# A change to a kernel

A Trainium2 kernel in raw Bass. Each change is traced through the code before it is run; then its result is given, and at the end why.

## The inputs

From the reference program:

~~~python
kernel_name = 'mk_flamingo_gated_d1_seqx_r8_024e00'
~~~

The reference program's inputs, by name, type and shape:

~~~text
x: float32 [32, 56, 128]
ctx_1024: float32 [32, 1500, 128]
g_xattn: float32 [1]
g_ffn: float32 [1]
L0_xattn_Wq: float32 [128, 1024]
L0_xattn_Wk: float32 [128, 1024]
L0_xattn_Wv: float32 [128, 1024]
L0_xattn_Wo: float32 [1024, 128]
L0_ffn_gamma1: float32 [128]
L0_ffn_Wq: float32 [128, 128]
L0_ffn_bq: float32 [128]
L0_ffn_Wdown: float32 [128, 64]
L0_ffn_bdown: float32 [64]
L0_ffn_Wup: float32 [64, 256]
L0_ffn_bup: float32 [256]
L0_ffn_Wo: float32 [128, 128]
L0_ffn_bo: float32 [128]
L0_ffn_gamma2: float32 [128]
L0_ffn_Wg: float32 [128, 8]
L0_ffn_bg: float32 [8]
L0_ffn_We: float32 [8, 128, 128]
~~~

## The kernel

This version passes the check below. Parts that the changes do not touch are left out, as marked.

~~~python
from contextlib import ExitStack
import numpy as np
import concourse.bass as bass
from concourse import mybir
ALU = mybir.AluOpType
ACT = mybir.ActivationFunctionType
AX = mybir.AxisListType
F32 = mybir.dt.float32
BF16 = mybir.dt.bfloat16
S = 56
D = 128
NP = 16
G = 64
TG = G + S
T = 2 * S
GT = 2 * T
DK = 64
C = 8
NT = 14
FH = 16
FD = 8
E = 8
L = 64
HP = 6
NC = 2
WARM_UP = 7
HIDE = -1e30
LN_EPS = 1e-5
RMS_EPS = 1e-6
COL_G1, COL_G2, COL_GATES, COL_WQ, COL_WO, COL_WG, COL_BQ, COL_BO, COL_BG, COLS = 0, 1, 2, 4, 132, 260, 268, 396, 524, 532
def first_step(f):
    return (128 * (f + 1) + T - 1) // T
TILE_AT = {first_step(f): f for f in range(NT)}
LAST_STEP = first_step(NT - 1) + 2
def fills_before(s):
    return 12 + 2 * (s - 2) + 2 * min(s - 2, 12)
def build(nc, xp, x_t, ctx2, ctx_t, wq, wk, wv_t, wo, fw, fup, fdn, fwe, out):
    with ExitStack() as stack:
        def sb(name, shape, dt=F32):
            return stack.enter_context(nc.sbuf_tensor(name, shape, dt))
        def two(name, shape, dt=F32):
            return [sb(f"{name}_{i}", shape, dt) for i in range(2)]
        def sem(name):
            return stack.enter_context(nc.semaphore(name))
        ps_a = stack.enter_context(nc.psum_tensor("ps_a", [128, 2, 512], F32))
        ps_b = stack.enter_context(nc.psum_tensor("ps_b", [128, 2, 512], F32))
        ps_c = stack.enter_context(nc.psum_tensor("ps_c", [128, 2, 512], F32))
        ps_e = stack.enter_context(nc.psum_tensor("ps_e", [128, 2, 512], F32))
# ... lines 49 to 56 left out
        xT = sb("xT", [128, NP * T])
        cT = sb("cT", [128, NP * T])
        ctx_sb = sb("ctx_sb", [128, 2 * NP, D])
        wq_sb = sb("wq_sb", [128, C, 128])
        wqc = sb("wqc", [128, C, 128])
        wk_sb = sb("wk_sb", [128, C, 128])
        wvt_sb = sb("wvt_sb", [128, C, D])
        wo_sb = sb("wo_sb", [128, C, D])
        m_sb = sb("m_sb", [128, C, 2, D])
# ... lines 66 to 74 left out
        gates = sb("gates", [128, 2])
        st1 = sb("st1", [128, NP, 6])
        mv1 = sb("mv1", [128, NP, 2])
        ve1 = sb("ve1", [128, NP])
        rstd1 = sb("rstd1", [128, NP])
        qT = two("qT", [128, C, GT])
        kT = two("kT", [128, C, GT])
        nmax = two("nmax", [128, 2, C], BF16)
        probs = two("probs", [128, C, 2, G])
        psums = two("psums", [128, C, 2])
        prinv = two("prinv", [128, C, 2])
        probsT = two("probsT", [128, C, T])
        zT = two("zT", [128, C, 2, T])
        x1T = sb("x1T", [128, NP * T])
        exb = [sb(f"exb_{i}", [128, E + 2, D]) for i in range(3)]
        st2 = two("st2", [128, 6])
# ... lines 91 to 133 left out
        a_full = (s["a0_full"], s["a1_full"])
        stored = (s["stored0"], s["stored1"])
        a_free = (s["a0_free"], s["a1_free"])
        def score_banks(p):
            return ps_c if p == 1 else ps_b
        block = stack.enter_context(nc.Block())
        @block.sync
        def _(sp):
            sp.dma_start(wk_sb[:, 0:4, :], wk[:, 0:512].rearrange("d (c f) -> d c f", c=4)).then_inc(s["wk0_in"], 16)
            sp.dma_start(cT[:, 0:GT], ctx_t[:, 0:GT]).then_inc(s["cT0_in"], 16)
            sp.dma_start(wq_sb[:, 0:4, :], wq[:, 0:512].rearrange("d (c f) -> d c f", c=4)).then_inc(s["wq0_in"], 16)
            sp.dma_start(xp_sb[:, 0:2, :], xp[:, 0:2, :]).then_inc(s["xp0_in"], 16)
            sp.dma_start(wvt_sb[:, :, :], wv_t.rearrange("(c p) d -> p c d", c=C)).then_inc(s["wvt_in"], 16)
            sp.dma_start(wo_sb[:, :, :], wo.rearrange("(c p) f -> p c f", c=C)).then_inc(s["wo_in"], 16)
            sp.dma_start(ctx_sb[:, 0:4, :], ctx2[:, 0:4, :]).then_inc(s["ctx0_in"], 16)
            sp.dma_start(xT[:, GT:], x_t[:, GT:]).then_inc(s["xT_in"], 16)
            sp.dma_start(cT[:, GT:], ctx_t[:, GT:]).then_inc(s["cT_in"], 16)
            sp.dma_start(fw_sb[:, :], fw).then_inc(s["fw_in"], 16)
            sp.dma_start(fup_sb[0:L + 1, :], fup).then_inc(s["fup_in"], 16)
            sp.dma_start(fdn_sb[0:L, :], fdn).then_inc(s["fdn_in"], 16)
            sp.dma_start(xp_sb[:, 2:NP, :], xp[:, 2:NP, :]).then_inc(s["xp_in"], 16)
            sp.dma_start(fwe_sb[:, :, :], fwe.rearrange("e d f -> d e f")).then_inc(s["fwe_in"], 16)
            sp.dma_start(ctx_sb[:, 4:8, :], ctx2[:, 4:8, :]).then_inc(s["ctx1_in"], 16)
            sp.dma_start(ctx_sb[:, 8:16, :], ctx2[:, 8:16, :]).then_inc(s["ctx2_in"], 16)
            sp.dma_start(ctx_sb[:, 16:32, :], ctx2[:, 16:32, :]).then_inc(s["ctx3_in"], 16)
            for f in range(NT):
                sp.wait_ge(s["out_ready"], f + 1)
                sp.dma_start(out[f * 128:(f + 1) * 128, :], out_sb[f % 2][:, :]).then_inc(stored[f % 2], 16)
            for b in range(2):
                sp.wait_ge(stored[b], 8 * NT)
        @block.gpsimd
        def _(pool):
# ... lines 166 to 181 left out
            def row_scales(lo, hi, n):
                pool.wait_ge(s["moments1"], hi)
                nc.gpsimd.tensor_scalar(ve1[:, lo:hi], mv1[:, lo:hi, 1], LN_EPS, float(DK), ALU.add, ALU.mult).then_inc(s["var1"], 1)
                pool.wait_ge(s["var1"], n)
                nc.gpsimd.tensor_tensor(rstd1[:, lo:hi], ve1[:, lo:hi], minus_half[:, lo:hi], ALU.pow).then_inc(s["rstd1_ready"], 1)
            def norm(p):
                pool.wait_ge(s["prinv_ready"], p + 1)
                pr = probs[p % 2]
                nc.gpsimd.tensor_tensor(pr[0:TG, NC:C, :, 0:S], pr[0:TG, NC:C, :, 0:S],
                                        prinv[p % 2][0:TG, NC:C, :].unsqueeze(3).to_broadcast([TG, C - NC, 2, S]),
                                        ALU.mult).then_inc(s["norm_pool"], 1)
# ... lines 193 to 232 left out
            def first_scale(f):
                pool.wait_ge(s["moments2"], f + 1)
                nc.gpsimd.tensor_scalar(ve2[f % 2][:, 0:1], mv2[f % 2][:, 1:2], LN_EPS, 1.0, ALU.add, ALU.mult)
                nc.gpsimd.tensor_scalar(ve2[f % 2][:, 1:2], mv2[f % 2][:, 1:2], 1 + RMS_EPS, LN_EPS * RMS_EPS,
                                        ALU.mult, ALU.add).then_inc(s["var2"], 1)
                pool.wait_ge(s["var2"], f + 1)
                nc.gpsimd.tensor_tensor(rstd2[f % 2][:, :], ve2[f % 2][:, :], minus_half[:, 0:2], ALU.pow).then_inc(s["rstd2_ready"], 1)
# ... lines 240 to 261 left out
        def _(act):
            act.dma_start(wk_sb[:, 4:8, :], wk[:, 512:1024].rearrange("d (c f) -> d c f", c=4)).then_inc(s["wk1_in"], 16)
            act.dma_start(xT[:, 0:GT], x_t[:, 0:GT]).then_inc(s["xT0_in"], 16)
            act.dma_start(wq_sb[:, 4:8, :], wq[:, 512:1024].rearrange("d (c f) -> d c f", c=4)).then_inc(s["wq1_in"], 16)
            act.wait_ge(s["consts"], 1)
            nc.scalar.activation(junk[:, 0:1], minus_half[:, 0:1], ACT.Exp)
            def project(dst, k, n):
                b = 1 - k % 2
                act.wait_ge(a_full[b], n)
                nc.scalar.copy(dst[:, 2 * k:2 * k + 2, :],
                               ps_a[:, b, 0:2 * GT].rearrange("p (c t) -> p c t", c=2)).then_inc(a_free[b], 1)
            def project_last(dst, k, n, ready):
                b = 1 - k % 2
                act.wait_ge(a_full[b], n)
                nc.scalar.copy(dst[:, 2 * k:2 * k + 2, :],
                               ps_a[:, b, 0:2 * GT].rearrange("p (c t) -> p c t", c=2)).then_inc(a_free[b], 1)
                act.wait_ge(a_free[b], n)
                act.sem_inc(s[ready], 1)
            def mixed(p, bt, n):
                z = zT[p % 2]
                for r in range(2):
                    act.wait_ge(a_full[r], n)
                    nc.scalar.copy(z[:, :, r, bt * S:(bt + 1) * S],
                                   ps_a[:, r, 0:C * S].rearrange("p (c q) -> p c q", c=C)).then_inc(a_free[r], 1)
            def exps(p):
                act.wait_ge(s["shifted"], p + 1)
                act.wait_ge(s["rstd1_ready"], 1 if p < 2 else 2)
                nc.scalar.activation(probs[p % 2][0:TG, :, :, 0:S].rearrange("p c r k -> p r c k"),
                                     score_banks(p)[0:TG, :, 0:C * S].rearrange("p r (c k) -> p r c k", c=C), ACT.Exp,
                                     scale=rstd1[0:TG, p:p + 1]).then_inc(s["probs_exp"], 1)
            def turned_probs(p):
                for half, done in enumerate(("p_lo", "p_hi")):
                    act.wait_ge(s[done], p + 1)
                    nc.scalar.copy(
                        probsT[p % 2][:, half * 4:(half + 1) * 4, :].rearrange("p c (b q) -> p c b q", b=2),
                        score_banks(p)[:, half, :].rearrange("p (c b q) -> p c b q", c=4, b=2)[:, :, :, 0:S]).then_inc(s["pT_ready"], 1)
            def x1_copy(f):
                act.wait_ge(s["f1_made"], f + 1)
                if f >= 3:
                    act.wait_ge(s["out_ready"], f - 2)
                nc.scalar.copy(exb[f % 3][:, E + 1, :], ps_e[:, f % 2, 0:D]).then_inc(s["x1_copied"], 1)
            def kv_copy(f):
                act.wait_ge(s["qkv_ready"], f + 1)
                nc.scalar.copy(ps_e[:, f % 2, 2 * D:4 * D], fqkv[f % 2][:, D:3 * D]).then_inc(s["kv_copied"], 1)
            def head_exps(f):
                act.wait_ge(s["lshift_ready"], f + 1)
                nc.scalar.activation(e_sb[f % 2][:, :, :].rearrange("p h g -> p (h g)"), ps_e[:, f % 2, 0:2 * D], ACT.Exp,
                                     scale=float(FD) ** -0.5).then_inc(s["e_ready"], 1)
            def o_copy(f):
                act.wait_ge(s["o_turned"], f + 1)
                nc.scalar.copy(oT[f % 2][:, :], ps_c[:, 0, 0:128]).then_inc(s["oT_ready"], 1)
            def squares(f):
                act.wait_ge(s["x2_ready"], f + 1)
                nc.scalar.activation(junk[:, :], x2[f % 2][:, :], ACT.Square, accum_out=ssq[f % 2][:, :]).then_inc(s["ssq_ready"], 1)
                nc.scalar.activation(exb[f % 3][:, E, :], x2[f % 2][:, :], ACT.Copy, scale=gates[:, 1:2])
            def x2_copy(f):
                act.wait_ge(s["x2_turned"], f + 1)
                nc.scalar.copy(x2T[f % 2][:, :], ps_c[:, 0, 128:256]).then_inc(s["x2T_ready"], 1)
            def gate_exps(f):
                act.wait_ge(s["gmax_ready"], f + 1)
                nc.scalar.activation(gexp[f % 2][:, :], glog[f % 2][:, :], ACT.Exp, bias=gmax[f % 2][:, :],
                                     accum_out=gsum[f % 2][:, :]).then_inc(s["gexp_ready"], 1)
            def experts(f):
                act.wait_ge(s["gate_ready"], f + 1)
                for e in range(E):
                    if e % 4 == 0:
                        act.wait_ge(s["experts_made"], 2 * f + 1 + e // 4)
                    last = nc.scalar.activation(exb[f % 3][:, e, :], ps_c[:, e // 4, (e % 4) * D:(e % 4 + 1) * D],
                                                ACT.Copy, scale=gate[f % 2][:, e:e + 1])
                last.then_inc(s["experts_ready"], 1)
            def project_all(dst, n):
                for k in range(4):
                    b = 1 - k % 2
                    act.wait_ge(a_full[b], n + k // 2)
                    nc.scalar.copy(dst[:, 2 * k:2 * k + 2, :],
                                   ps_a[:, b, 0:2 * GT].rearrange("p (c t) -> p c t", c=2)).then_inc(a_free[b], 1)
            project_all(kT[0], 1)
            act.wait_ge(s["wq_centred"], 1)
            nc.scalar.copy(wqc[:, 0:4, :], ps_e[:, 0, :].rearrange("p (c f) -> p c f", c=4)).then_inc(s["wqc_copied_act"], 1)
            project_all(qT[0], 3)
            exps(0)
            exps(1)
            act.wait_ge(s["fw_in"], 16)
            nc.scalar.activation(gates[:, :], fw_sb[:, COL_GATES:COL_GATES + 2], ACT.Tanh).then_inc(s["gates_ready"], 1)
            project_all(qT[1], 5)
            turned_probs(0)
            mixed(0, 0, 7)
            turned_probs(1)
            mixed(0, 1, 8)
            for k in range(2):
                act.wait_ge(a_full[1 - k], 9)
                nc.scalar.copy(kT[1][:, 2 * k:2 * k + 2, :],
                               ps_a[:, 1 - k, 0:2 * GT].rearrange("p (c t) -> p c t", c=2)).then_inc(a_free[1 - k], 1)
            mixed(1, 0, 10)
            for k in range(2, 4):
                act.wait_ge(a_full[3 - k], 11)
                nc.scalar.copy(kT[1][:, 2 * k:2 * k + 2, :],
                               ps_a[:, 3 - k, 0:2 * GT].rearrange("p (c t) -> p c t", c=2)).then_inc(a_free[3 - k], 1)
            mixed(1, 1, 12)
            for t in range(2, LAST_STEP + 1):
                fa, fb, fc = (TILE_AT.get(t - k) for k in range(3))
                n = fills_before(t)
                more = t // 2 + 1 < NP // 2
                dst = (qT, kT)[t % 2][(t // 2 + 1) % 2]
                if fc is not None:
                    o_copy(fc)
                if t < NP:
                    exps(t)
                if fc is not None:
                    squares(fc)
                    x2_copy(fc)
                if more:
                    project(dst, 0, n + 1)
                    project(dst, 1, n + 1)
                if fb is not None:
                    head_exps(fb)
                if fa is not None:
                    x1_copy(fa)
                if more:
                    project(dst, 2, n + 2)
                    project(dst, 3, n + 2)
                    n += 2
                if fc is not None:
                    gate_exps(fc)
                if t < NP:
                    turned_probs(t)
                    mixed(t, 0, n + 1)
                if fc is not None:
                    experts(fc)
                if fa is not None:
                    kv_copy(fa)
                if t < NP:
                    mixed(t, 1, n + 2)
        @block.vector
        def _(dve):
            for i in range(2):
                nc.vector.memset(probs[i][:, :, :, S:G], 0.0).then_inc(s["pads_zeroed"], 1)
            def rows(lo, hi):
                for p in range(lo, hi):
                    ins = nc.vector.bn_stats(st1[:, p, :], xp_sb[:, p, :])
                return ins
            def score_max(p):
                dve.wait_ge(s["scores_made"], p + 1)
                nc.vector.tensor_reduce(nmax[p % 2][0:TG, :, :], score_banks(p)[0:TG, :, 0:C * S].rearrange("p r (c k) -> p r c k", c=C),
                                        AX.X, ALU.max, negate=True).then_inc(s["nmax_ready"], 1)
            def prob_sums(p):
                dve.wait_ge(s["probs_exp"], p + 1)
                nc.vector.tensor_reduce(psums[p % 2][0:TG, :, :], probs[p % 2][0:TG, :, :, 0:S], AX.X, ALU.add).then_inc(s["psum_ready"], 1)
            def norm(p):
                dve.wait_ge(s["psum_ready"], p + 1)
                nc.vector.reciprocal(prinv[p % 2][0:TG, :, :], psums[p % 2][0:TG, :, :]).then_inc(s["prinv_ready"], 1)
                dve.wait_ge(s["prinv_ready"], p + 1)
                pr = probs[p % 2]
                nc.vector.tensor_tensor(pr[0:TG, 0:NC, :, 0:S], pr[0:TG, 0:NC, :, 0:S],
                                        prinv[p % 2][0:TG, 0:NC, :].unsqueeze(3).to_broadcast([TG, NC, 2, S]),
                                        ALU.mult).then_inc(s["norm_dve"], 1)
            def new_x1(p):
                dve.wait_ge(s["y_made"], p + 1)
                nc.vector.scalar_tensor_tensor(out=x1T[:, p * T:(p + 1) * T], in0=ps_a[:, 0, 0:T], scalar=gates[:, 0:1],
                                               in1=xT[:, p * T:(p + 1) * T], op0=ALU.mult, op1=ALU.add).then_inc(s["x1T_ready"], 1)
            def tile_stats(f):
                dve.wait_ge(s["x1_copied"], f + 1)
                nc.vector.bn_stats(st2[f % 2][:, :], exb[f % 3][:, E + 1, :]).then_inc(s["stats2"], 1)
                dve.wait_ge(s["stats2"], f + 1)
                nc.vector.bn_aggr(mv2[f % 2][:, :], st2[f % 2][:, :]).then_inc(s["moments2"], 1)
            def scaled_qkv(f):
                dve.wait_ge(s["rstd2_ready"], f + 1)
                nc.vector.scalar_tensor_tensor(out=fqkv[f % 2][:, :], in0=ps_e[:, f % 2, D:4 * D], scalar=rstd2[f % 2][:, 1:2],
                                               in1=bias[:, :], op0=ALU.mult, op1=ALU.add).then_inc(s["qkv_ready"], 1)
            def products(f):
                dve.wait_ge(s["kv_copied"], f + 1)
                nc.vector.tensor_tensor(
                    prod1[:, HP:FH, :, :],
                    ps_e[:, f % 2, 2 * D:3 * D].rearrange("p (g d) -> p g d", g=FH).unsqueeze(1).to_broadcast([128, FH - HP, FH, FD]),
                    fqkv[f % 2][:, HP * FD:D].rearrange("p (h d) -> p h d", h=FH - HP).unsqueeze(2).to_broadcast([128, FH - HP, FH, FD]),
                    ALU.mult).then_inc(s["prod1_ready"], 1)
            def logits(f):
                dve.wait_ge(s["prod1_ready"], f + 1)
                dve.wait_ge(s["prod1_pool"], f + 1)
                nc.vector.tensor_reduce(ps_e[:, f % 2, 0:2 * D].rearrange("p (h g) -> p h g", h=FH), prod1[:, :, :, :],
                                        AX.X, ALU.add).then_inc(s["logit_ready"], 1)
            def shifted_logits(f):
                lg = ps_e[:, f % 2, 0:2 * D].rearrange("p (h g) -> p h g", h=FH)
                dve.wait_ge(s["logit_ready"], f + 1)
                nc.vector.tensor_reduce(lmax[f % 2][:, :], lg, AX.X, ALU.max).then_inc(s["lmax_ready"], 1)
                dve.wait_ge(s["lmax_ready"], f + 1)
                nc.vector.tensor_tensor(lg, lg, lmax[f % 2][:, :].unsqueeze(2).to_broadcast([128, FH, FH]),
                                        ALU.subtract).then_inc(s["lshift_ready"], 1)
# ... lines 450 to 467 left out
            def new_x2(f):
                dve.wait_ge(s["o_made"], f + 1)
                dve.wait_ge(s["ub_ready"], f + 1)
                nc.vector.tensor_tensor(x2[f % 2][:, :], ps_c[:, 1, 0:D], ub_sb[f % 2][:, :], ALU.add).then_inc(s["x2_ready"], 1)
            def gate_logits(f):
                dve.wait_ge(s["glog_made"], f + 1)
                dve.wait_ge(s["r2_ready"], f + 1)
                nc.vector.scalar_tensor_tensor(out=glog[f % 2][:, :], in0=ps_c[:, 1, 256:256 + E], scalar=r2[f % 2][:, :],
                                               in1=fw_sb[:, COL_BG:COL_BG + E], op0=ALU.mult, op1=ALU.add).then_inc(s["glog_ready"], 1)
                dve.wait_ge(s["glog_ready"], f + 1)
                nc.vector.tensor_reduce(gmax[f % 2][:, :], glog[f % 2][:, :], AX.X, ALU.max, negate=True).then_inc(s["gmax_ready"], 1)
            def gate_sum(f):
                dve.wait_ge(s["gexp_ready"], f + 1)
                nc.vector.reciprocal(ginv[f % 2][:, :], gsum[f % 2][:, :]).then_inc(s["ginv_ready"], 1)
# ... lines 482 to 491 left out
            for r in range(2):
                dve.wait_ge(s["m_made"], 1 + r)
                nc.vector.tensor_copy(m_sb[:, 0:4, r, :], ps_e[:, r, :].rearrange("p (c f) -> p c f", c=4)).then_inc(s["m_copied"], 1)
            prob_sums(0)
            norm(0)
            prob_sums(1)
            norm(1)
            for r in range(2):
                dve.wait_ge(s["m_made"], 3 + r)
                nc.vector.tensor_copy(m_sb[:, 4:8, r, :], ps_e[:, r, :].rearrange("p (c f) -> p c f", c=4)).then_inc(s["m_copied"], 1)
            dve.wait_ge(s["fup_in"], 16)
            nc.vector.tensor_copy(bdb[0:L + 1, :], fup_sb[0:L + 1, 2 * D:2 * D + 1].to_broadcast([L + 1, 128])).then_inc(s["bdb_ready"], 1)
# ... lines 504 to 508 left out
            dve.wait_ge(s["up_made"], 1)
            nc.vector.tensor_scalar(w1[:, D:3 * D], ps_e[:, 0, 0:2 * D], fw_sb[:, COL_G1:COL_G1 + 1], None, ALU.mult).then_inc(s["w1_ready"], 1)
            dve.wait_ge(s["up_made"], 2)
            nc.vector.tensor_copy(bias[:, D:3 * D], ps_e[:, 1, 0:2 * D]).then_inc(s["bias_copied"], 1)
# ... lines 513 to 517 left out
            for p in range(2, NP):
                ins = nc.vector.bn_aggr(mv1[:, p, :], st1[:, p, :])
            ins.then_inc(s["moments1"], 13)
            dve.wait_ge(s["fwe_in"], 16)
            nc.vector.tensor_scalar(fwe_sb[:, :, :], fwe_sb[:, :, :], fw_sb[:, COL_G2:COL_G2 + 1], None, ALU.mult).then_inc(s["experts_scaled"], 1)
            dve.wait_ge(s["gates_ready"], 1)
            new_x1(0)
            for t in range(2, LAST_STEP + 1):
                fa, fb, fc = (TILE_AT.get(t - k) for k in range(3))
                if fb is not None:
# ... lines 528 to 533 left out
                    new_x2(fc)
                if fb is not None:
                    shifted_logits(fb)
                if t <= NP:
                    new_x1(t - 1)
                if t < NP:
                    prob_sums(t)
                    norm(t)
# ... lines 542 to 555 left out
        def _(pe):
            pe.wait_ge(s["consts"], 2)
            for _n in range(WARM_UP):
                nc.tensor.matmul(ps_b[:, 0, 0:128], ident[:, :], ident[:, :], start=True, stop=True)
            def mm(o, lhsT, rhs, start=True, stop=True):
                return nc.tensor.matmul(o, lhsT, rhs, start=start, stop=stop, skip_group_check=True)
            def project(w, src, g, k, n):
                b = 1 - k % 2
                if n > 1:
                    pe.wait_ge(a_free[b], n - 1)
                for j in range(2):
                    ins = mm(ps_a[:, b, j * GT:(j + 1) * GT], w[:, 2 * k + j, :], src[:, g * GT:(g + 1) * GT])
                ins.then_inc(a_full[b], 1)
            def scores(p):
                banks, q, k, t0 = score_banks(p), qT[p // 2 % 2], kT[p // 2 % 2], p % 2 * T
                if p >= 2:
                    pe.wait_ge(s["pT_ready"], 2 * p)
                for r in range(2):
                    mm(banks[0:TG, r, 0:C * S], ident_b[0:TG, 0:TG], hide_b[0:TG, :, :].rearrange("p c k -> p (c k)"), stop=False)
                for ch in range(C):
                    for bt, r in ((0, 0), (1, 1), (1, 0), (0, 1)):
                        t = slice(t0 + bt * S, t0 + (bt + 1) * S)
                        ins = mm(banks[bt * G:bt * G + S, r, ch * S:(ch + 1) * S], q[r * G:(r + 1) * G, ch, t],
                                 k[r * G:(r + 1) * G, ch, t], start=False, stop=False)
                ins.then_inc(s["scores_made"], 1)
            def shift(p):
                pe.wait_ge(s["nmax_ready"], p + 1)
                for r in range(2):
                    ins = mm(score_banks(p)[0:TG, r, 0:C * S], ident_b[0:TG, 0:TG],
                             nmax[p % 2][0:TG, r, :].unsqueeze(2).to_broadcast([TG, C, S]), start=False)
                ins.then_inc(s["shifted"], 1)
            def turn_probs(p):
                pe.wait_ge(s["norm_dve"], p + 1)
                pe.wait_ge(s["norm_pool"], p + 1)
                for ch in range(C):
                    ins = nc.tensor.transpose(score_banks(p)[:, ch // 4, ch % 4 * 128:ch % 4 * 128 + TG],
                                              probs[p % 2][0:TG, ch, :, :].rearrange("p r k -> p (r k)"), ident[0:TG, 0:TG])
                    if ch % 4 == 3:
                        ins.then_inc(s["p_hi" if ch // 4 else "p_lo"], 1)
            def mix(p, bt, n):
                if bt == 0:
                    pe.wait_ge(s["pT_ready"], 2 * p + 2)
                    if p >= 14:
                        pe.wait_ge(s["x1T_ready"], p)
                for r in range(2):
                    pe.wait_ge(a_free[r], n - 1)
                    mm(ps_a[:, r, 0:C * S], ctx_sb[r * G:r * G + S, 2 * p + bt, :],
                       probsT[p % 2][r * G:r * G + S, :, bt * S:(bt + 1) * S]).then_inc(a_full[r], 1)
            def new_y(p, half, n):
                if half == 0:
                    pe.wait_ge(a_free[1], n)
                    pe.wait_ge(a_free[0], n)
                for h in range(8 * half, 8 * half + 8):
                    ins = mm(ps_a[:, 0, 0:T], m_sb[:, h // 2, h % 2, :], zT[p % 2][:, h // 2, h % 2, :], start=(h == 0), stop=(h == 15))
                if half:
                    ins.then_inc(s["y_made"], 1)
            def first(f):
                if f >= 2:
                    pe.wait_ge(s["prod2_ready"], f - 1)
                mm(ps_e[:, f % 2, :], x1T[:, f * 128:(f + 1) * 128], wx[:, :]).then_inc(s["f1_made"], 1)
            def turn_o(f):
                pe.wait_ge(s["onorm_ready"], f + 1)
                if f > 0:
                    pe.wait_ge(s["experts_ready"], f)
                nc.tensor.transpose(ps_c[:, 0, 0:128], onorm[f % 2][:, :], ident[:, :]).then_inc(s["o_turned"], 1)
            def new_o(f):
                pe.wait_ge(s["oT_ready"], f + 1)
                mm(ps_c[:, 1, 0:D], oT[f % 2][:, :], fw_sb[:, COL_WO:COL_WO + D]).then_inc(s["o_made"], 1)
            def turn_x2(f):
                pe.wait_ge(s["x2_ready"], f + 1)
                nc.tensor.transpose(ps_c[:, 0, 128:256], x2[f % 2][:, :], ident[:, :]).then_inc(s["x2_turned"], 1)
            def gate_logits(f):
                pe.wait_ge(s["x2T_ready"], f + 1)
                mm(ps_c[:, 1, 256:256 + E], x2T[f % 2][:, :], fwg_sb[:, :]).then_inc(s["glog_made"], 1)
            def expert_half(f, n):
                if n == 0:
                    pe.wait_ge(s["glog_ready"], f + 1)
                mm(ps_c[:, n, :], x2T[f % 2][:, :], fwe_sb[:, n * 4:(n + 1) * 4, :].rearrange("p e f -> p (e f)")).then_inc(s["experts_made"], 1)
            def combine(half):
                for c in range(4 * half, 4 * half + 4):
                    for r in range(2):
                        ins = mm(ps_e[:, r, c % 4 * D:(c % 4 + 1) * D], wvt_sb[r * G:(r + 1) * G, c, :], wo_sb[r * G:(r + 1) * G, c, :])
                        if c % 4 == 3:
                            ins.then_inc(s["m_made"], 1)
            pe.wait_ge(s["cT0_in"], 16)
            for k in range(4):
                if k % 2 == 0:
                    pe.wait_ge(s["wk1_in" if k else "wk0_in"], 16)
                project(wk_sb, cT, 0, k, 1 + k // 2)
            pe.wait_ge(s["consts"], 4)
            for n in range(2):
                pe.wait_ge(s["wq1_in" if n else "wq0_in"], 16)
                mm(ps_e[:, n, :], cmat[:, :], wq_sb[:, 4 * n:4 * n + 4, :].rearrange("p c f -> p (c f)")).then_inc(s["wq_centred"], 1)
            pe.wait_ge(s["xT0_in"], 16)
            for k in range(4):
                if k % 2 == 0:
                    pe.wait_ge(s["wqc_copied_dve" if k else "wqc_copied_act"], 1)
                project(wqc, xT, 0, k, 3 + k // 2)
            pe.wait_ge(s["mask_ready"], 1)
            for b in range(2):
                pe.wait_ge(a_free[b], 4)
            scores(0)
            scores(1)
# ... lines 659 to 662 left out
            shift(1)
            pe.wait_ge(s["xT_in"], 16)
            for k in range(4):
                project(wqc, xT, 1, k, 5 + k // 2)
            pe.wait_ge(s["pads_zeroed"], 2)
            turn_probs(0)
            pe.wait_ge(s["m_copied"], 2)
            combine(1)
            pe.wait_ge(s["ctx0_in"], 16)
            mix(0, 0, 7)
            turn_probs(1)
            pe.wait_ge(s["m_copied"], 4)
            pe.wait_ge(s["fdn_in"], 16)
            mm(ps_e[:, 0, 0:2 * D], fdn_sb[0:L, :], fup_sb[0:L, 0:2 * D]).then_inc(s["up_made"], 1)
            pe.wait_ge(s["bdb_ready"], 1)
            mm(ps_e[:, 1, 0:2 * D], bdb[0:L + 1, :], fup_sb[0:L + 1, 0:2 * D]).then_inc(s["up_made"], 1)
            mix(0, 1, 8)
            pe.wait_ge(s["cT_in"], 16)
            project(wk_sb, cT, 1, 0, 9)
            project(wk_sb, cT, 1, 1, 9)
            mix(1, 0, 10)
            pe.wait_ge(s["w1_ready"], 1)
            mm(ps_e[:, 0, 0:3 * D], cmat[:, :], w1[:, :]).then_inc(s["wx_made"], 1)
            project(wk_sb, cT, 1, 2, 11)
            project(wk_sb, cT, 1, 3, 11)
            mix(1, 1, 12)
            new_y(0, 0, 12)
            new_y(0, 1, 12)
            for t in range(2, LAST_STEP + 1):
                fa, fc = TILE_AT.get(t), TILE_AT.get(t - 2)
                n = fills_before(t)
                more = t // 2 + 1 < NP // 2
                w, src = ((wqc, xT), (wk_sb, cT))[t % 2]
                if t < NP:
                    if t in (2, 4, 8):
                        pe.wait_ge(s[{2: "ctx1_in", 4: "ctx2_in", 8: "ctx3_in"}[t]], 16)
                    scores(t)
                if fc is not None:
                    turn_o(fc)
                if t <= NP:
                    if t == 2:
                        pe.wait_ge(s["x1T_ready"], 1)
                    new_y(t - 1, 0, n)
                if t < NP:
                    shift(t)
                if fc is not None:
                    new_o(fc)
                if t <= NP:
                    new_y(t - 1, 1, n)
                if fc is not None:
                    turn_x2(fc)
                if more:
                    project(w, src, t // 2 + 1, 0, n + 1)
                    pe.wait_ge(s["x1T_ready"], t)
                    project(w, src, t // 2 + 1, 1, n + 1)
                if fc is not None:
                    gate_logits(fc)
                if fa is not None:
                    if fa == 0:
                        pe.wait_ge(s["wx_ready"], 1)
                        pe.wait_ge(s["bias_copied"], 1)
                    pe.wait_ge(s["x1T_ready"], t)
                    first(fa)
                if more:
                    project(w, src, t // 2 + 1, 2, n + 2)
                    project(w, src, t // 2 + 1, 3, n + 2)
                    n += 2
                if t < NP:
                    turn_probs(t)
                if fc is not None:
                    if fc == 0:
                        pe.wait_ge(s["experts_scaled"], 1)
                    expert_half(fc, 0)
                if t < NP:
                    mix(t, 0, n + 1)
                if fc is not None:
                    expert_half(fc, 1)
                if t < NP:
                    mix(t, 1, n + 2)
def kernel(**inputs):
    import concourse.bacc as bacc
    from concourse.bass_utils import run_bass_kernel_spmd
    def rows(a, n):
        return np.ascontiguousarray(np.broadcast_to(np.asarray(a).reshape(1, -1), (n, np.asarray(a).size)))
    i = {k: np.asarray(v) for k, v in inputs.items()}
    x = i["x"]
    ctx = i["ctx_1024"][:, :S, :]
    xp = np.zeros((2, G, NP, D), np.float32)
    xp[:, :S] = x.reshape(NP, 2, S, D).transpose(1, 2, 0, 3)
    ctx2 = np.zeros((2, G, 2 * NP, D), np.float32)
    ctx2[:, :S] = ctx.transpose(1, 0, 2)
    col = lambda a: a.reshape(-1, 1)
    fw = np.concatenate([
        col(i["L0_ffn_gamma1"]), col(i["L0_ffn_gamma2"]), rows(i["g_xattn"], D), rows(i["g_ffn"], D),
        i["L0_ffn_Wq"], i["L0_ffn_Wo"], i["L0_ffn_Wg"], rows(i["L0_ffn_bq"], D), rows(i["L0_ffn_bo"], D),
        rows(i["L0_ffn_bg"], D)], axis=1)
    up = np.concatenate([i["L0_ffn_Wup"], rows(i["L0_ffn_bup"], 1)], axis=0).reshape(L + 1, FH, 2, FD)
    down_b = np.concatenate([col(i["L0_ffn_bdown"]), np.ones((1, 1), np.float32)], axis=0)
    fup = np.concatenate([up[:, :, 0, :].reshape(L + 1, D), up[:, :, 1, :].transpose(0, 2, 1).reshape(L + 1, D), down_b], axis=1)
    laid = {
        "xp": xp.reshape(128, NP, D), "x_t": x.reshape(-1, D).T, "ctx2": ctx2.reshape(128, 2 * NP, D),
        "ctx_t": ctx.reshape(-1, D).T, "wq": i["L0_xattn_Wq"], "wk": i["L0_xattn_Wk"], "wv_t": i["L0_xattn_Wv"].T,
        "wo": i["L0_xattn_Wo"], "fw": fw, "fup": fup, "fdn": i["L0_ffn_Wdown"].T, "fwe": i["L0_ffn_We"],
    }
    nc = bacc.Bacc("TRN2", target_bir_lowering=False, num_devices=1)
    arrays, args = {}, []
    for name, a in laid.items():
        a = np.ascontiguousarray(a)
        arrays[f"in_{name}"] = a
        args.append(nc.dram_tensor(f"in_{name}", a.shape, mybir.dt.from_np(a.dtype), kind="ExternalInput").ap())
    out = nc.dram_tensor("out", (NP * T, D), F32, kind="ExternalOutput").ap()
    build(nc, *args, out)
    r = run_bass_kernel_spmd(nc, [arrays], core_ids=[0])
    return r.results[0]["out"].reshape(x.shape)
~~~

## The check

Each version is built for the chip and then run in the instruction-level simulator with its race detector on. The run must end, and the outputs must be finite and agree with the reference within bounds. A version can fail by a data race, a semaphore race, a deadlock, NaN or inf, wrong values, a read of memory that it has not written, or a refusal by the build. The simulator fills memory that was never written with NaN and refuses most reads of bytes that still belong to an earlier tile. The race detector takes semaphore waits and drains, with what follows from them, as order. Queue order serves between TensorE's matmuls and transposes, except in the row-tile case below; on another engine it does not order a compute instruction's write after an earlier compute instruction's read, whatever the distance. It also counts as data races, when nothing orders them, two engines on one PSUM bank and 32-partition quadrant, reads included; two matmuls from different row tiles of one tiling mode into one bank and quadrant; and two Pool instructions in which different Q7 cores both read or both write the same 16 partitions, the cores being counted from each operand's start partition. A wait on an engine's compute instruction covers its earlier compute instructions. Most reads of SBUF or PSUM bytes last written under another tensor's name are refused, padding included.

## Change 1, to the kernel above

~~~diff
--- before.py
+++ after.py
@@ -28,12 +28,51 @@
 LN_EPS = 1e-5
 RMS_EPS = 1e-6
 COL_G1, COL_G2, COL_GATES, COL_WQ, COL_WO, COL_WG, COL_BQ, COL_BO, COL_BG, COLS = 0, 1, 2, 4, 132, 260, 268, 396, 524, 532
-def first_step(f):
-    return (128 * (f + 1) + T - 1) // T
-TILE_AT = {first_step(f): f for f in range(NT)}
-LAST_STEP = first_step(NT - 1) + 2
-def fills_before(s):
-    return 12 + 2 * (s - 2) + 2 * min(s - 2, 12)
+Y_RUNS = [(0, 2), (2, 2), (4, 2), (6, 2), (8, 2)] + [(p, 1) for p in range(10, NP)]
+RUN_AT = {p + n: k for k, (p, n) in enumerate(Y_RUNS)}
+RUN_OF = {q: k for k, (p, n) in enumerate(Y_RUNS) for q in range(p, p + n)}
+def tiles_at():
+    at, step = {}, 0
+    for f in range(NT):
+        p, n = Y_RUNS[RUN_OF[(128 * (f + 1) - 1) // T]]
+        step = max(step + 1, p + n)
+        at[step] = f
+    return at
+TILE_AT = tiles_at()
+LAST_STEP = max(TILE_AT) + 2
+LAST_RUN = {f: RUN_OF[(128 * (f + 1) - 1) // T] for f in range(NT)}
+PROJECT_AT = {t: [(k, t // 2 + 1, n) for k in "qk" for n in range(4)] for t in range(3, NP - 2, 2)}
+def bank_uses():
+    uses, count, runs = {}, [0, 0], [0]
+    def fill(name, b):
+        count[b] += 1
+        uses[name] = (b, count[b], runs[0] if b == 0 else 0)
+    def projections(kind, g, which=range(4)):
+        for k in which:
+            fill((kind, g, k), 1 - k % 2)
+    def mixes(p, bt):
+        for r in range(2):
+            fill(("z", p, bt, r), r)
+    projections("k", 0)
+    projections("q", 0)
+    projections("q", 1)
+    mixes(0, 0)
+    mixes(0, 1)
+    projections("k", 1, (0, 1))
+    mixes(1, 0)
+    projections("k", 1, (2, 3))
+    mixes(1, 1)
+    for t in range(2, LAST_STEP + 1):
+        if t in RUN_AT:
+            uses["y", RUN_AT[t]] = tuple(count)
+            runs[0] += 1
+        for kind, g, k in PROJECT_AT.get(t, ()):
+            projections(kind, g, (k,))
+        if t < NP:
+            mixes(t, 0)
+            mixes(t, 1)
+    return uses
+USES = bank_uses()
 def build(nc, xp, x_t, ctx2, ctx_t, wq, wk, wv_t, wo, fw, fup, fdn, fwe, out):
     with ExitStack() as stack:
         def sb(name, shape, dt=F32):
@@ -78,13 +117,13 @@
         ve1 = sb("ve1", [128, NP])
         rstd1 = sb("rstd1", [128, NP])
         qT = two("qT", [128, C, GT])
-        kT = two("kT", [128, C, GT])
+        kT = sb("kT", [128, C, GT])
         nmax = two("nmax", [128, 2, C], BF16)
         probs = two("probs", [128, C, 2, G])
         psums = two("psums", [128, C, 2])
         prinv = two("prinv", [128, C, 2])
         probsT = two("probsT", [128, C, T])
-        zT = two("zT", [128, C, 2, T])
+        zT = two("zT", [128, C, 2, GT])
         x1T = sb("x1T", [128, NP * T])
         exb = [sb(f"exb_{i}", [128, E + 2, D]) for i in range(3)]
         st2 = two("st2", [128, 6])
@@ -265,23 +304,17 @@
             act.dma_start(wq_sb[:, 4:8, :], wq[:, 512:1024].rearrange("d (c f) -> d c f", c=4)).then_inc(s["wq1_in"], 16)
             act.wait_ge(s["consts"], 1)
             nc.scalar.activation(junk[:, 0:1], minus_half[:, 0:1], ACT.Exp)
-            def project(dst, k, n):
-                b = 1 - k % 2
+            def project(kind, g, k):
+                b, n, _ = USES[kind, g, k]
+                dst = qT[g % 2] if kind == "q" else kT
                 act.wait_ge(a_full[b], n)
                 nc.scalar.copy(dst[:, 2 * k:2 * k + 2, :],
                                ps_a[:, b, 0:2 * GT].rearrange("p (c t) -> p c t", c=2)).then_inc(a_free[b], 1)
-            def project_last(dst, k, n, ready):
-                b = 1 - k % 2
-                act.wait_ge(a_full[b], n)
-                nc.scalar.copy(dst[:, 2 * k:2 * k + 2, :],
-                               ps_a[:, b, 0:2 * GT].rearrange("p (c t) -> p c t", c=2)).then_inc(a_free[b], 1)
-                act.wait_ge(a_free[b], n)
-                act.sem_inc(s[ready], 1)
-            def mixed(p, bt, n):
-                z = zT[p % 2]
+            def mixed(p, bt):
+                z, q0 = zT[p // 2 % 2], p % 2 * T + bt * S
                 for r in range(2):
-                    act.wait_ge(a_full[r], n)
-                    nc.scalar.copy(z[:, :, r, bt * S:(bt + 1) * S],
+                    act.wait_ge(a_full[r], USES["z", p, bt, r][1])
+                    nc.scalar.copy(z[:, :, r, q0:q0 + S],
                                    ps_a[:, r, 0:C * S].rearrange("p (c q) -> p c q", c=C)).then_inc(a_free[r], 1)
             def exps(p):
                 act.wait_ge(s["shifted"], p + 1)
@@ -321,77 +354,74 @@
                 act.wait_ge(s["gmax_ready"], f + 1)
                 nc.scalar.activation(gexp[f % 2][:, :], glog[f % 2][:, :], ACT.Exp, bias=gmax[f % 2][:, :],
                                      accum_out=gsum[f % 2][:, :]).then_inc(s["gexp_ready"], 1)
-            def experts(f):
-                act.wait_ge(s["gate_ready"], f + 1)
-                for e in range(E):
-                    if e % 4 == 0:
-                        act.wait_ge(s["experts_made"], 2 * f + 1 + e // 4)
-                    last = nc.scalar.activation(exb[f % 3][:, e, :], ps_c[:, e // 4, (e % 4) * D:(e % 4 + 1) * D],
+            def experts(f, half):
+                if half == 0:
+                    act.wait_ge(s["gate_ready"], f + 1)
+                act.wait_ge(s["experts_made"], 2 * f + 1 + half)
+                for e in range(4 * half, 4 * half + 4):
+                    last = nc.scalar.activation(exb[f % 3][:, e, :], ps_c[:, half, e % 4 * D:(e % 4 + 1) * D],
                                                 ACT.Copy, scale=gate[f % 2][:, e:e + 1])
-                last.then_inc(s["experts_ready"], 1)
-            def project_all(dst, n):
-                for k in range(4):
-                    b = 1 - k % 2
-                    act.wait_ge(a_full[b], n + k // 2)
-                    nc.scalar.copy(dst[:, 2 * k:2 * k + 2, :],
-                                   ps_a[:, b, 0:2 * GT].rearrange("p (c t) -> p c t", c=2)).then_inc(a_free[b], 1)
-            project_all(kT[0], 1)
+                if half:
+                    last.then_inc(s["experts_ready"], 1)
+            for k in range(4):
+                project("k", 0, k)
             act.wait_ge(s["wq_centred"], 1)
             nc.scalar.copy(wqc[:, 0:4, :], ps_e[:, 0, :].rearrange("p (c f) -> p c f", c=4)).then_inc(s["wqc_copied_act"], 1)
-            project_all(qT[0], 3)
+            for k in range(4):
+                project("q", 0, k)
             exps(0)
             exps(1)
             act.wait_ge(s["fw_in"], 16)
             nc.scalar.activation(gates[:, :], fw_sb[:, COL_GATES:COL_GATES + 2], ACT.Tanh).then_inc(s["gates_ready"], 1)
-            project_all(qT[1], 5)
+            for k in range(4):
+                project("q", 1, k)
             turned_probs(0)
-            mixed(0, 0, 7)
+            mixed(0, 0)
             turned_probs(1)
-            mixed(0, 1, 8)
-            for k in range(2):
-                act.wait_ge(a_full[1 - k], 9)
-                nc.scalar.copy(kT[1][:, 2 * k:2 * k + 2, :],
-                               ps_a[:, 1 - k, 0:2 * GT].rearrange("p (c t) -> p c t", c=2)).then_inc(a_free[1 - k], 1)
-            mixed(1, 0, 10)
-            for k in range(2, 4):
-                act.wait_ge(a_full[3 - k], 11)
-                nc.scalar.copy(kT[1][:, 2 * k:2 * k + 2, :],
-                               ps_a[:, 3 - k, 0:2 * GT].rearrange("p (c t) -> p c t", c=2)).then_inc(a_free[3 - k], 1)
-            mixed(1, 1, 12)
+            mixed(0, 1)
+            act.wait_ge(s["scores_made"], 2)
+            project("k", 1, 0)
+            project("k", 1, 1)
+            mixed(1, 0)
+            project("k", 1, 2)
+            project("k", 1, 3)
+            mixed(1, 1)
             for t in range(2, LAST_STEP + 1):
                 fa, fb, fc = (TILE_AT.get(t - k) for k in range(3))
-                n = fills_before(t)
-                more = t // 2 + 1 < NP // 2
-                dst = (qT, kT)[t % 2][(t // 2 + 1) % 2]
+                fills = PROJECT_AT.get(t, ())
                 if fc is not None:
                     o_copy(fc)
+                for n, fill in enumerate(fills):
+                    if n == 3:
+                        break
+                    project(*fill)
                 if t < NP:
                     exps(t)
                 if fc is not None:
                     squares(fc)
                     x2_copy(fc)
-                if more:
-                    project(dst, 0, n + 1)
-                    project(dst, 1, n + 1)
                 if fb is not None:
                     head_exps(fb)
+                for n, fill in enumerate(fills):
+                    if n == 4:
+                        act.wait_ge(s["scores_made"], t + 1)
+                    if n >= 3:
+                        project(*fill)
                 if fa is not None:
                     x1_copy(fa)
-                if more:
-                    project(dst, 2, n + 2)
-                    project(dst, 3, n + 2)
-                    n += 2
                 if fc is not None:
                     gate_exps(fc)
                 if t < NP:
                     turned_probs(t)
-                    mixed(t, 0, n + 1)
-                if fc is not None:
-                    experts(fc)
+                    mixed(t, 0)
+                if fc is not None:
+                    experts(fc, 0)
+                if t < NP:
+                    mixed(t, 1)
+                if fc is not None:
+                    experts(fc, 1)
                 if fa is not None:
                     kv_copy(fa)
-                if t < NP:
-                    mixed(t, 1, n + 2)
         @block.vector
         def _(dve):
             for i in range(2):
@@ -415,10 +445,11 @@
                 nc.vector.tensor_tensor(pr[0:TG, 0:NC, :, 0:S], pr[0:TG, 0:NC, :, 0:S],
                                         prinv[p % 2][0:TG, 0:NC, :].unsqueeze(3).to_broadcast([TG, NC, 2, S]),
                                         ALU.mult).then_inc(s["norm_dve"], 1)
-            def new_x1(p):
-                dve.wait_ge(s["y_made"], p + 1)
-                nc.vector.scalar_tensor_tensor(out=x1T[:, p * T:(p + 1) * T], in0=ps_a[:, 0, 0:T], scalar=gates[:, 0:1],
-                                               in1=xT[:, p * T:(p + 1) * T], op0=ALU.mult, op1=ALU.add).then_inc(s["x1T_ready"], 1)
+            def new_x1(k):
+                p, n = Y_RUNS[k]
+                dve.wait_ge(s["y_made"], k + 1)
+                nc.vector.scalar_tensor_tensor(out=x1T[:, p * T:(p + n) * T], in0=ps_a[:, 0, 0:n * T], scalar=gates[:, 0:1],
+                                               in1=xT[:, p * T:(p + n) * T], op0=ALU.mult, op1=ALU.add).then_inc(s["x1T_ready"], 1)
             def tile_stats(f):
                 dve.wait_ge(s["x1_copied"], f + 1)
                 nc.vector.bn_stats(st2[f % 2][:, :], exb[f % 3][:, E + 1, :]).then_inc(s["stats2"], 1)
@@ -521,7 +552,6 @@
             dve.wait_ge(s["fwe_in"], 16)
             nc.vector.tensor_scalar(fwe_sb[:, :, :], fwe_sb[:, :, :], fw_sb[:, COL_G2:COL_G2 + 1], None, ALU.mult).then_inc(s["experts_scaled"], 1)
             dve.wait_ge(s["gates_ready"], 1)
-            new_x1(0)
             for t in range(2, LAST_STEP + 1):
                 fa, fb, fc = (TILE_AT.get(t - k) for k in range(3))
                 if fb is not None:
@@ -534,8 +564,8 @@
                     new_x2(fc)
                 if fb is not None:
                     shifted_logits(fb)
-                if t <= NP:
-                    new_x1(t - 1)
+                if t in RUN_AT:
+                    new_x1(RUN_AT[t])
                 if t < NP:
                     prob_sums(t)
                     norm(t)
@@ -559,15 +589,20 @@
                 nc.tensor.matmul(ps_b[:, 0, 0:128], ident[:, :], ident[:, :], start=True, stop=True)
             def mm(o, lhsT, rhs, start=True, stop=True):
                 return nc.tensor.matmul(o, lhsT, rhs, start=start, stop=stop, skip_group_check=True)
-            def project(w, src, g, k, n):
-                b = 1 - k % 2
+            def free_bank(b, n, runs):
                 if n > 1:
                     pe.wait_ge(a_free[b], n - 1)
+                if runs:
+                    pe.wait_ge(s["x1T_ready"], runs)
+            def project(kind, g, k):
+                w, src = (wqc, xT) if kind == "q" else (wk_sb, cT)
+                b, n, runs = USES[kind, g, k]
+                free_bank(b, n, runs)
                 for j in range(2):
                     ins = mm(ps_a[:, b, j * GT:(j + 1) * GT], w[:, 2 * k + j, :], src[:, g * GT:(g + 1) * GT])
                 ins.then_inc(a_full[b], 1)
             def scores(p):
-                banks, q, k, t0 = score_banks(p), qT[p // 2 % 2], kT[p // 2 % 2], p % 2 * T
+                banks, q, k, t0 = score_banks(p), qT[p // 2 % 2], kT, p % 2 * T
                 if p >= 2:
                     pe.wait_ge(s["pT_ready"], 2 * p)
                 for r in range(2):
@@ -592,24 +627,27 @@
                                               probs[p % 2][0:TG, ch, :, :].rearrange("p r k -> p (r k)"), ident[0:TG, 0:TG])
                     if ch % 4 == 3:
                         ins.then_inc(s["p_hi" if ch // 4 else "p_lo"], 1)
-            def mix(p, bt, n):
+            def mix(p, bt):
                 if bt == 0:
                     pe.wait_ge(s["pT_ready"], 2 * p + 2)
-                    if p >= 14:
-                        pe.wait_ge(s["x1T_ready"], p)
                 for r in range(2):
-                    pe.wait_ge(a_free[r], n - 1)
+                    free_bank(*USES["z", p, bt, r])
                     mm(ps_a[:, r, 0:C * S], ctx_sb[r * G:r * G + S, 2 * p + bt, :],
                        probsT[p % 2][r * G:r * G + S, :, bt * S:(bt + 1) * S]).then_inc(a_full[r], 1)
-            def new_y(p, half, n):
+            def new_y(k, half):
+                p, n = Y_RUNS[k]
                 if half == 0:
-                    pe.wait_ge(a_free[1], n)
-                    pe.wait_ge(a_free[0], n)
+                    for b in range(2):
+                        pe.wait_ge(a_free[b], USES["y", k][b])
+                    if k:
+                        pe.wait_ge(s["x1T_ready"], k)
                 for h in range(8 * half, 8 * half + 8):
-                    ins = mm(ps_a[:, 0, 0:T], m_sb[:, h // 2, h % 2, :], zT[p % 2][:, h // 2, h % 2, :], start=(h == 0), stop=(h == 15))
+                    ins = mm(ps_a[:, 0, 0:n * T], m_sb[:, h // 2, h % 2, :], zT[p // 2 % 2][:, h // 2, h % 2, p % 2 * T:(p % 2 + n) * T],
+                             start=(h == 0), stop=(h == 15))
                 if half:
                     ins.then_inc(s["y_made"], 1)
             def first(f):
+                pe.wait_ge(s["x1T_ready"], LAST_RUN[f] + 1)
                 if f >= 2:
                     pe.wait_ge(s["prod2_ready"], f - 1)
                 mm(ps_e[:, f % 2, :], x1T[:, f * 128:(f + 1) * 128], wx[:, :]).then_inc(s["f1_made"], 1)
@@ -641,7 +679,7 @@
             for k in range(4):
                 if k % 2 == 0:
                     pe.wait_ge(s["wk1_in" if k else "wk0_in"], 16)
-                project(wk_sb, cT, 0, k, 1 + k // 2)
+                project("k", 0, k)
             pe.wait_ge(s["consts"], 4)
             for n in range(2):
                 pe.wait_ge(s["wq1_in" if n else "wq0_in"], 16)
@@ -650,7 +688,7 @@
             for k in range(4):
                 if k % 2 == 0:
                     pe.wait_ge(s["wqc_copied_dve" if k else "wqc_copied_act"], 1)
-                project(wqc, xT, 0, k, 3 + k // 2)
+                project("q", 0, k)
             pe.wait_ge(s["mask_ready"], 1)
             for b in range(2):
                 pe.wait_ge(a_free[b], 4)
@@ -663,70 +701,61 @@
             shift(1)
             pe.wait_ge(s["xT_in"], 16)
             for k in range(4):
-                project(wqc, xT, 1, k, 5 + k // 2)
+                project("q", 1, k)
             pe.wait_ge(s["pads_zeroed"], 2)
             turn_probs(0)
             pe.wait_ge(s["m_copied"], 2)
             combine(1)
             pe.wait_ge(s["ctx0_in"], 16)
-            mix(0, 0, 7)
+            mix(0, 0)
             turn_probs(1)
             pe.wait_ge(s["m_copied"], 4)
             pe.wait_ge(s["fdn_in"], 16)
             mm(ps_e[:, 0, 0:2 * D], fdn_sb[0:L, :], fup_sb[0:L, 0:2 * D]).then_inc(s["up_made"], 1)
             pe.wait_ge(s["bdb_ready"], 1)
             mm(ps_e[:, 1, 0:2 * D], bdb[0:L + 1, :], fup_sb[0:L + 1, 0:2 * D]).then_inc(s["up_made"], 1)
-            mix(0, 1, 8)
+            mix(0, 1)
             pe.wait_ge(s["cT_in"], 16)
-            project(wk_sb, cT, 1, 0, 9)
-            project(wk_sb, cT, 1, 1, 9)
-            mix(1, 0, 10)
+            project("k", 1, 0)
+            project("k", 1, 1)
+            mix(1, 0)
             pe.wait_ge(s["w1_ready"], 1)
             mm(ps_e[:, 0, 0:3 * D], cmat[:, :], w1[:, :]).then_inc(s["wx_made"], 1)
-            project(wk_sb, cT, 1, 2, 11)
-            project(wk_sb, cT, 1, 3, 11)
-            mix(1, 1, 12)
-            new_y(0, 0, 12)
-            new_y(0, 1, 12)
+            project("k", 1, 2)
+            project("k", 1, 3)
+            mix(1, 1)
             for t in range(2, LAST_STEP + 1):
-                fa, fc = TILE_AT.get(t), TILE_AT.get(t - 2)
-                n = fills_before(t)
-                more = t // 2 + 1 < NP // 2
-                w, src = ((wqc, xT), (wk_sb, cT))[t % 2]
+                fa, fc, run = TILE_AT.get(t), TILE_AT.get(t - 2), RUN_AT.get(t)
+                fills = PROJECT_AT.get(t, ())
                 if t < NP:
                     if t in (2, 4, 8):
                         pe.wait_ge(s[{2: "ctx1_in", 4: "ctx2_in", 8: "ctx3_in"}[t]], 16)
                     scores(t)
                 if fc is not None:
                     turn_o(fc)
-                if t <= NP:
-                    if t == 2:
-                        pe.wait_ge(s["x1T_ready"], 1)
-                    new_y(t - 1, 0, n)
+                if run is not None:
+                    new_y(run, 0)
+                for fill in fills[0:3]:
+                    project(*fill)
                 if t < NP:
                     shift(t)
                 if fc is not None:
                     new_o(fc)
-                if t <= NP:
-                    new_y(t - 1, 1, n)
+                if run is not None:
+                    new_y(run, 1)
+                for fill in fills[3:6]:
+                    project(*fill)
                 if fc is not None:
                     turn_x2(fc)
-                if more:
-                    project(w, src, t // 2 + 1, 0, n + 1)
-                    pe.wait_ge(s["x1T_ready"], t)
-                    project(w, src, t // 2 + 1, 1, n + 1)
-                if fc is not None:
-                    gate_logits(fc)
+                for fill in fills[6:8]:
+                    project(*fill)
                 if fa is not None:
                     if fa == 0:
                         pe.wait_ge(s["wx_ready"], 1)
                         pe.wait_ge(s["bias_copied"], 1)
-                    pe.wait_ge(s["x1T_ready"], t)
                     first(fa)
-                if more:
-                    project(w, src, t // 2 + 1, 2, n + 2)
-                    project(w, src, t // 2 + 1, 3, n + 2)
-                    n += 2
+                if fc is not None:
+                    gate_logits(fc)
                 if t < NP:
                     turn_probs(t)
                 if fc is not None:
@@ -734,11 +763,11 @@
                         pe.wait_ge(s["experts_scaled"], 1)
                     expert_half(fc, 0)
                 if t < NP:
-                    mix(t, 0, n + 1)
+                    mix(t, 0)
                 if fc is not None:
                     expert_half(fc, 1)
                 if t < NP:
-                    mix(t, 1, n + 2)
+                    mix(t, 1)
 def kernel(**inputs):
     import concourse.bacc as bacc
     from concourse.bass_utils import run_bass_kernel_spmd
~~~

### Trace

1. The diff, hunk by hunk.
- Constants: `Y_RUNS`, `RUN_AT`, `RUN_OF`, `TILE_AT`, `LAST_RUN`, `PROJECT_AT` and `USES` replace `first_step` and `fills_before`.
- Buffers: `kT` becomes one buffer instead of two; `zT` goes from T to GT columns, still two buffers.
- ACT: `project` and `mixed` take bank and count from `USES`; `experts` is split by half; the projections are re-placed, with a new `scores_made` wait; `kv_copy` moves to after `mixed(t, 1)`.
- DVE: `new_x1` handles one run (1 or 2 pairs) and is called at `t in RUN_AT`; the call before the loop goes.
- PE: new `free_bank`; `project`, `mix`, `new_y` and `first` are rewritten; the loop puts `fills[0:3]`, `[3:6]` and `[6:8]` at three places.

2. Tables.
- `Y_RUNS` has five pairs (0,2)..(8,2) as indices 0..4, then singles (10,1)..(15,1) as indices 5..10.
- `RUN_AT` is {2:0, 4:1, 6:2, 8:3, 10:4, 11:5, 12:6, 13:7, 14:8, 15:9, 16:10}.
- `TILE_AT`: f=0 has row 127, pair 1, run 0, step 2. f=1 has row 255, pair 2, run 1, step 4. f=2 gets max(5,4)=5. Then 6, 7, 8, 9, and f=7 (pair 9, run 4) gets 10. From there one per step, to f=13 at 16. `LAST_STEP` is 18. Fourteen distinct steps, so no tile is lost.
- `PROJECT_AT` has t = 3, 5, 7, 9, 11, 13 for groups 2..7, with eight fills each: q0..q3, k0..k3.

3. Bank counts of the prologue. k0 takes 1 and 2 on each bank, q0 takes 3 and 4, q1 takes 5 and 6, mixes(0,·) take 7 and 8, k1 chunks 0 and 1 take 9, mix(1,0) 10, k1 chunks 2 and 3 take 11, mix(1,1) 12. These equal the former literals, and ACT copies in the same order.

4. Does `scores(2)` still see all of group 1 in `kT`, now that `new_y(0, ...)` with its wait for 12 comes after it? `scores(2)` itself waits for `pT_ready` 4, which ACT gives before copying k1. But `mix(1, 1)` earlier in the PE queue calls `free_bank` with n=12, so both `a_free` values have reached 11, the copies of k1 chunks 2 and 3. Those waits cover the earlier ACT copies. Closed by `pe.wait_ge(a_free[b], n - 1)`.

5. Is single `kT` overwritten while it is being read? Group 1 is written after `act.wait_ge(s["scores_made"], 2)`, so scores(0) and scores(1) have finished. At t=3, fill n=4 (k0) waits for `scores_made` 4, covering scores(3). At t=11 it waits for 12. Next, scores(4) waits for `pT_ready` 8, from `turned_probs(3)`, which ACT issues after every step-3 projection copy. For `qT[0]` at t=3, scores(0) and scores(1) finished before `exps(1)` could pass `shifted` 2. These hold.

6. `zT`. Pairs 0 and 1 write columns 0:112 and 112:224 of `zT[0]`; `new_y(0)` reads `p % 2 * T:(p % 2 + n) * T` = 0:224, after both banks reach 12. Pair 4 rewrites `zT[0]` at t=4 behind an `a_full` of a mix that PE issues after new_y(0), and matmuls complete in program order. The y output is 224 fp32 columns, inside one bank. Single run 5 (p=10) reads `zT[1]` columns 0:112. Widths agree with `new_x1`.

7. Trip t=2 on PE: scores(2), `new_y(0, 0)` with waits (12,12), no fills, shift, `new_y(0, 1)` raising `y_made` to 1. DVE's new_x1(0) raises `x1T_ready` to 1. `first(0)` waits for 1. Mix(2,0) on bank 0 has runs=1, so it waits for new_x1's read of `ps_a` bank 0. This advances.

8. Trip t=3: no run. PE issues q0 (bank 1), q1 (bank 0), q2 (bank 1), with bank-0 `runs` = 1, already met. `shift(3)` follows, then q3, k0, k1, turn_x2 if any, k2, k3. ACT copies q0..q2, then exps(3), then the others. k1 on PE needs q3's copy, which ACT makes after `head_exps(0)`; that follows a DVE chain fed by step-2 work. The printed lines show no cycle. Trips t=4, 6, 8 and 10 have a run and no fills; 5, 7 and 9 have fills and no run.

9. Trip t=11 has both. Can a fill stand between the halves of y? `run` is 5. PE order is `new_y(run, 0)`, `for fill in fills[0:3]: project(*fill)`, `shift(t)`, new_o, `new_y(run, 1)`. The second fill is ("q", 6, 1), with b = 1 - 1 = 0, the very bank that holds the half-accumulated y. What does its wait ask? In `bank_uses`, at t=11 `uses["y", 5]` is recorded and then `runs[0] += 1` runs before the projections. Runs 0..4 were counted at 2, 4, 6, 8 and 10, so the value becomes 6 and the tuple for ("q", 6, 1) carries runs = 6. `free_bank` therefore executes `pe.wait_ge(s["x1T_ready"], 6)`.

10. Who supplies the sixth increment? `new_x1(5)`, whose first line is `dve.wait_ge(s["y_made"], 6)`. `y_made` rises only under `if half:`, once per run, and is 5 after run 4. The sixth rise is in `new_y(5, 1)`, behind the waiting fill in PE's own stream. The wait sits in that stream, and the permitted TensorE reorder described by the Trainium skill's TensorE page moves weight loads only, never a later matmul past it. PE waits for DVE and DVE waits for PE.

11. Could ACT or another engine break the cycle? ACT then waits for `a_full[0]` of q1, which PE has not filled. The printed increments of `x1T_ready` are in new_x1 alone, and `first` waits for `LAST_RUN[f] + 1`, which matches one per run. Without that wait the fill would have destroyed the half sum, but the wait is there, so the program stops instead.

12. Remaining places. Experts half 0 read `ps_c` bank 0 while PE writes half 1 into bank 1: different banks. `turn_o` still waits for `experts_ready`, given by half 1. The later gate_logits still waits for `x2T_ready`. `kv_copy` comes later but still waits for `qkv_ready`. The left-out Pool loop (gating, products and others) and left-out DVE lines cannot be judged from here. `zT` and `kT` together grow by 7168 B; the total cannot be formed.

13. Weighing. The early steps show no unordered access in the printed lines. The cycle at t=11 depends on no timing: the second fill needs run 5 consumed, while run 5's second half is queued behind it. The forecast is a hang at step 11, PE standing at `x1T_ready` 6 and DVE at `y_made` 6.

Verdict before the run: it deadlocks (chance of passing: 3 in 100).

### Result

The version deadlocked.

~~~text
DeadlockException: Deadlock detected!
simulate(): machine quiescent with 8 timeline(s) still parked — deadlock:
  Core 0: PE waits for ACT, ACT waits for PE.
  Core 0: PE is stuck at I-2750 (EventSemaphore, just before kernel.py:591): a0_free (Sem138) is 31 and must be >= 32. ACT I-830 (TensorCopy, kernel.py:311) would add 1, but comes 2 instructions after I-826, where ACT is stuck; 32 more instructions would add to it.
  Core 0: ACT is stuck at I-826 (TensorCopy, kernel.py:352): x2_turned (Sem188) is 2 and must be >= 3. PE I-2754 (Matmult, kernel.py:664) would add 1, but comes 3 instructions after I-2750, where PE is stuck; 11 more instructions would add to it.
  Core 0: SP is stuck at I-74 (DMACopy, kernel.py:200): out_ready (Sem201) is 2 and must be >= 3. PL I-248 (TensorTensor, kernel.py:253) would add 1, but comes 11 instructions after I-230, where PL is stuck; 11 more instructions would add to it.
  Core 0: DVE is stuck at I-1576 (EventSemaphore, just before kernel.py:506): glog_made (Sem190) is 2 and must be >= 3. PE I-2766 (Matmult, kernel.py:591) would add 1, but comes 11 instructions after I-2750, where PE is stuck; 11 more instructions would add to it.
  Core 0: PL is stuck at I-230 (EventSemaphore, just before kernel.py:270): ginv_ready (Sem194) is 2 and must be >= 3. DVE I-1584 (Reciprocal, kernel.py:512) would add 1, but comes 5 instructions after I-1576, where DVE is stuck; 11 more instructions would add to it.
~~~

## Trying a fix

The message shows a cycle that the trace did not find. `a0_free` on PE's line, 31 against 32, belongs to step t=7. Bank 0 counts 12 fills in the prologue and 14, 20, 22, 28, 30 after t=2 to 6. Then q1 is fill 31, q3 is 32 and k1 is 33. PE stands at k1, the last of `fills[3:6]`, waiting for the copy of q3. ACT makes that copy after `x2_copy(2)`, which needs `x2_turned` 3; `turn_x2(2)` stands behind k1. At t=5 `fc` is None. The slice `fills[3:6]` before `turn_x2` set this off: only q3 and k0 can precede it, since both need copies made before `x2_copy`. The same slip, a fill before what frees its bank, recurs at t=11 and 13, as trace steps 9 and 10 found. Pairing runs 10-11 and 12-13 keeps runs off those steps.

~~~diff
--- before.py
+++ after.py
@@ -29,5 +29,5 @@
 RMS_EPS = 1e-6
 COL_G1, COL_G2, COL_GATES, COL_WQ, COL_WO, COL_WG, COL_BQ, COL_BO, COL_BG, COLS = 0, 1, 2, 4, 132, 260, 268, 396, 524, 532
-Y_RUNS = [(0, 2), (2, 2), (4, 2), (6, 2), (8, 2)] + [(p, 1) for p in range(10, NP)]
+Y_RUNS = [(p, 2) for p in range(0, NP - 2, 2)] + [(p, 1) for p in range(NP - 2, NP)]
 RUN_AT = {p + n: k for k, (p, n) in enumerate(Y_RUNS)}
 RUN_OF = {q: k for k, (p, n) in enumerate(Y_RUNS) for q in range(p, p + n)}
@@ -744,9 +744,9 @@
                 if run is not None:
                     new_y(run, 1)
-                for fill in fills[3:6]:
+                for fill in fills[3:5]:
                     project(*fill)
                 if fc is not None:
                     turn_x2(fc)
-                for fill in fills[6:8]:
+                for fill in fills[5:8]:
                     project(*fill)
                 if fa is not None:
~~~

With k1 behind `turn_x2`, ACT can pass `x2_copy` and `head_exps` and then copy q3. Runs now fall at steps 2, 4, ..., 14, 15 and 16, while fills stay at odd steps up to 13, so no fill meets a half-made y. The tiles from 8 on move to steps 12 to 17 and `LAST_STEP` becomes 19. The risk is a left-out Pool or DVE line that assumes the former steps, or a later race; the printed waits all follow the tables. Chance of passing: 83 in 100.

The patched version passed the check.

The run confirms that the patch's two parts, the new `Y_RUNS` and the moved k1, together cure the deadlock; neither was tested alone, nor was the patched version run on a chip. Given up are k1's place ahead of `turn_x2` and the single runs of pairs 10 to 13; tiles 8 to 13 come one step later. "the printed waits all follow the tables" is false: `pe.wait_ge(a_free[b], 4)` and ACT's `t + 1` for `scores_made` do not. The trace named t=11 only; t=13 follows from the same tables.

## Why change 1 failed

A bank's refill waits for the copy of its former fill, so on PE it must not stand ahead of work that ACT needs before it makes that copy. `free_bank` and ACT's in-order stream set this rule. Before the change PE issued `turn_x2` before all projections of a step, and ACT made `x2_copy` before all their copies, so the orders agreed.

The code decides it: two in-order streams wait on each other, so a chip would hang too (not run).

The trace in hindsight. The verdict was right, but by a cause that the run did not reach: steps 9 to 11 blame t=11, and the run stops at t=7.

Step 8 came near the real pair: "The printed lines show no cycle" is true of t=3, where `fc` is None. It then passes over 5, 7 and 9 as "fills and no run" without asking at which of them `fc` is set; at t=7 it is.

Step 13 is false: "The forecast is a hang at step 11, PE standing at `x1T_ready` 6 and DVE at `y_made` 6". PE stands at `a0_free` 32 and DVE at `glog_made` 3, in step 7.

Steps 9 and 10 hold as a reading of the code: the t=11 cycle is a second fault that the first one hid, and no run shows it. The patched version lacks it, since its `Y_RUNS` puts runs at even steps up to 14 and then at 15 and 16, while `PROJECT_AT` ends at 13.

To carry over. When bank fills are moved among other work in two engines' streams, write both orders side by side for the first trip of each combination of live optional branches (t=7 has fills and a finished tile but no run), and check each bank's refill against the consumer's place in its own stream.
